# A change to a kernel

A Trainium2 kernel in Tile for eight cores. Each change is traced through the code before it is run; then its result is given, and at the end why.

## The inputs

From the reference program:

~~~python
kernel_name = 'mk_vit_tower_cls_d1_tok_img1024_r4_d35e48'
~~~

The reference program's inputs, by name, type and shape, before any split over the cores:

~~~text
x: bfloat16 [4, 512, 256, 4]
cls_tok: bfloat16 [1, 1, 256]
L0_tok_W0: bfloat16 [512, 256]
L0_tok_W1: bfloat16 [512, 256]
L0_tok_Wo: bfloat16 [256, 512]
L0_attn_Wq1: bfloat16 [256, 256]
L0_attn_Wq2: bfloat16 [256, 256]
L0_attn_Wk1: bfloat16 [256, 256]
L0_attn_Wk2: bfloat16 [256, 256]
L0_attn_Wv: bfloat16 [256, 512]
L0_attn_Wc: bfloat16 [512, 256]
L0_attn_lq1: bfloat16 [16, 16]
L0_attn_lk1: bfloat16 [16, 16]
L0_attn_lq2: bfloat16 [16, 16]
L0_attn_lk2: bfloat16 [16, 16]
L0_ffn_router_w: bfloat16 [64, 256]
L0_ffn_correction_bias: bfloat16 [64]
L0_ffn_up_w: bfloat16 [64, 256, 128]
L0_ffn_down_w: bfloat16 [64, 128, 256]
L0_ffn_shared_up_w: bfloat16 [256, 512]
L0_ffn_shared_down_w: bfloat16 [512, 256]
~~~

## The kernel

This version passes the check below. Parts that the changes do not touch are left out, as marked.

~~~python
import contextlib
import math
import ml_dtypes
import numpy as np
import concourse.bass as bass
import concourse.tile as tile
from concourse import mybir
BF = mybir.dt.bfloat16
F32 = mybir.dt.float32
ALU = mybir.AluOpType
ACTF = mybir.ActivationFunctionType
AX = mybir.AxisListType
LAMBDA_INIT = 0.8 - 0.6 * math.exp(-0.3 * (2 - 1))
LN_EPS = 1e-5
NEG = -1.0e30
BIGMASK = 3.0e38
SAFE = 40.0
BSCALE = 33.0
def input_shard_spec():
    return {"x": (("core_a", "core_b"), None, None, None)}
def _consts():
    ident = np.eye(128, dtype=np.float32)
# ... lines 23 to 34 left out
    st = np.concatenate([ident, aug, bdm.reshape(128, 256), eye32, hsel], axis=1)
    m1 = np.zeros((2, 128, 256), np.float32)
    mm = np.zeros((2, 128, 64), np.float32)
# ... lines 38 to 52 left out
    pt = np.concatenate([mm, m1], axis=2)
    rows = np.zeros((128, 129), np.float32)
# ... lines 55 to 58 left out
def kernel(tc, ins, outs):
    nc = tc.nc
    PE, ACT, DVE, POOL, SP = nc.tensor, nc.scalar, nc.vector, nc.gpsimd, nc.sync
    out = outs[0]
    mm = PE.matmul
# ... lines 64 to 69 left out
    with contextlib.ExitStack() as es:
        wp = es.enter_context(tc.sbuf_pool(name="wp", bufs=1))
        ps = es.enter_context(tc.psum_pool(name="ps", bufs=1))
        dr = es.enter_context(tc.tile_pool(name="dr", bufs=1, space=bass.MemoryType.DRAM))
        def PS(dtype=F32):
            return ps.tile([128, 2, 512 if dtype == F32 else 1024], dtype, tag="s", bufs=2, name="pss")
        def P1(shape, dtype=F32, tag="p", name="psx"):
            return ps.tile(shape, dtype, tag=tag, bufs=2 if tag == "p" else 1, name=name + tag)
        def W(shape, dtype, name, tag=None):
            return wp.tile(shape, dtype, name=name, tag=tag or name, bufs=1)
        stt = W([128, st_np.shape[1]], BF, "stt")
        ptt = W([128, pt_np.shape[2]], BF, "ptt")
        rows = W([128, 129], F32, "rows")
# ... lines 83 to 88 left out
        def xload(eng, H, o):
            p_ = par if o == 0 else 1 - par
            eng.dma_start(
                out=x_sb[:, 2 * H + o, :],
                in_=xv[bass.ds(p_, 1), 128 * H : 128 * H + 128, :].rearrange("o n f -> (o n) f"),
            )
# ... lines 95 to 138 left out
        ident = stt[:, 0:128]
# ... lines 140 to 152 left out
        wkp = W([128, 2, 8, 4, 32], BF, "wkp")
# ... lines 154 to 160 left out
        LI = 1.0 - LAMBDA_INIT
# ... lines 162 to 186 left out
        DVE.tensor_reduce(out=grm[:], in_=grs[:], axis=AX.X, op=ALU.max)
        pf = P1([1, 2, 128], BF, tag="m")
        for a in range(2):
            PE.transpose(out=pf[:, a, :], in_=grm[:, a : a + 1], identity=ident)
        fl = W([1, 2], F32, "fl")
        DVE.tensor_reduce(out=fl[:], in_=pf[:], axis=AX.X, op=ALU.max)
        fbb = W([1, 1], BF, "fbb")
        DVE.tensor_tensor(out=fbb[:], in0=fl[:, 0:1], in1=fl[:, 1:2], op=ALU.add)
        fli = W([1, 1], mybir.dt.int32, "fli")
        DVE.tensor_scalar(out=fli[:], in0=fbb[:], scalar1=SAFE / BSCALE, scalar2=None, op0=ALU.is_gt)
        pnb = P1([128, 1], tag="m")
        mm(out=pnb[:], lhsT=augr, rhs=fbb[:], start=True, stop=True)
        nb = W([128, 1], F32, "nb")
        DVE.tensor_copy(out=nb[:], in_=pnb[:])
# ... lines 201 to 203 left out
        w0t, w1t, xt = (wallt[:, i] for i in range(3))
        wot = W([128, 4, 256], BF, "wot")
        def ecopy(eng, o, i):
            if eng is ACT:
                ACT.copy(out=o, in_=i)
            else:
                DVE.tensor_copy(out=o, in_=i)
        xs = x_sb[:].rearrange("p j (d e) -> p j d e", e=4)
        pwt = PS(BF)[:].rearrange("p a (k t f) -> p a k t f", k=2, t=4)
        for a, wsrc in enumerate((w0, w1)):
            for kt in range(2):
                for t in range(4):
                    PE.transpose(out=pwt[:, a, kt, t, :], in_=wsrc[:, t, kt * 128 : kt * 128 + 128], identity=ident)
        for a in range(2):
            ACT.copy(out=wallt[:, a], in_=pwt[:, a].rearrange("p k t f -> p k (t f)"))
        def at(H, n, k=0):
            return slice(n * H + k, n * H + k + n) if isinstance(H, int) else bass.ds(n * H + k, n)
        def xtr(H):
            pt = P1([128, 2, 2, 128], BF)
            for o in range(2):
                for kt in range(2):
                    PE.transpose(out=pt[:, kt, o, :], in_=xs[:, slice(2 * H + o, 2 * H + o + 1) if isinstance(H, int) else bass.ds(2 * H + o, 1), kt * 128 : kt * 128 + 128, 0].rearrange("p o c -> p (o c)"), identity=ident)
            DVE.tensor_copy(out=xt[:, :, at(H, 256)], in_=pt[:].rearrange("p k j f -> p k (j f)"))
        hid = W([128, 4, 512], BF, "hid")
        grelu = W([128, 4, 512], BF, "grelu")
        def mlp(H):
            c = at(H, 256)
            for e2 in range(2):
                es_ = slice(2 * e2, 2 * e2 + 2)
                pgu = PS()[:].rearrange("p a (e c) -> p a e c", e=2)
                pg, pu = pgu[:, 0], pgu[:, 1]
                for w_, p_ in ((w0t, pg), (w1t, pu)):
                    for u in range(2):
                        et = 2 * e2 + u
                        for kt in range(2):
                            i_ = mm(out=p_[:, u, :], lhsT=w_[:, kt, et * 128 : et * 128 + 128], rhs=xt[:, kt, c], start=kt == 0, stop=kt == 1)
                            if u == 0 and kt == 0 and isinstance(H, int):
                                tc.keep_in_program_order(i_)
                ACT.activation(out=grelu[:, es_, c], in_=pg, func=ACTF.Relu)
                DVE.tensor_tensor(out=hid[:, es_, c], in0=pu, in1=grelu[:, es_, c], op=ALU.mult)
        def wotr():
            pt = P1([128, 4, 2, 128], BF)
            for et in range(4):
                for dt in range(2):
                    PE.transpose(out=pt[:, et, dt, :], in_=wo[:, dt, et * 128 : et * 128 + 128], identity=ident)
            for k, eng in enumerate((ACT, DVE)):
                ecopy(eng, wot[:, 2 * k : 2 * k + 2], pt[:, 2 * k : 2 * k + 2].rearrange("p e d f -> p e (d f)"))
        def rstd_from_var(dst, var, n, scale=1.0, bias=None):
            ACT.activation(out=dst, in_=var, func=ACTF.Ln, scale=scale, bias=(bias if bias is not None else eps_t)[0:n, :])
            ACT.activation(out=dst, in_=dst, func=ACTF.Exp, scale=-0.5)
        mhalf = W([128, 4], F32, "mhalf")
        POOL.memset(mhalf[:], -0.5)
        def rstd_pool(dst, var, n, eps):
            POOL.tensor_scalar(out=dst, in0=var, scalar1=eps, scalar2=None, op0=ALU.add)
            w_ = dst.shape[1]
            POOL.tensor_tensor(out=dst, in0=dst, in1=mhalf[0:n, 0:w_] if len(dst.shape) == 2 else mhalf[0:n, 0:w_].unsqueeze(2), op=ALU.pow)
        hnt = W([128, 2, 512], BF, "hnt")
        def lnh_a(H, x_=""):
            bn = W([128, 2, 6], F32, f"bn{x_ or H}")
            mv = W([128, 2, 2], F32, f"mv{x_ or H}")
            ph = P1([128, 2, 256])
            for o in range(2):
                for et in range(4):
                    hc = slice(256 * H + 128 * o, 256 * H + 128 * o + 128) if isinstance(H, int) else bass.ds(256 * H + 128 * o, 128)
                    mm(out=ph[:, o, :], lhsT=hid[:, et, hc], rhs=wot[:, et, :], start=et == 0, stop=et == 3)
                DVE.bn_stats(out=bn[:, o, :], in_=ph[:, o, :])
                DVE.bn_aggr(out=mv[:, o, :], in_=bn[:, o, :])
            return ph, mv
        def lnh_r(H, st, x_=""):
            ph, mv = st
            rs = W([128, 2, 1], F32, f"rs{x_ or H}")
            nb_ = W([128, 1], F32, f"nbb{x_ or H}")
            hn = wp.tile([128, 2, 256], BF, tag="hn", bufs=2, name="hnx")
            rstd_from_var(rs[:], mv[:, :, 1:2], 128)
            DVE.scalar_tensor_tensor(out=nb_[:], in0=mv[:, 1, 0:1], scalar=-1.0, in1=rs[:, 1, :], op0=ALU.mult, op1=ALU.mult)
            DVE.tensor_scalar(out=hn[:, 0, :], in0=ph[:, 0, :], scalar1=mv[:, 0, 0:1], scalar2=rs[:, 0, :], op0=ALU.subtract, op1=ALU.mult)
            ACT.activation(out=hn[:, 1, :], in_=ph[:, 1, :], func=ACTF.Identity, scale=rs[:, 1, :], bias=nb_[:])
            return hn
        def lnh_b(H, hn):
            pt = P1([128, 2, 2, 128], BF)
            for kt in range(2):
                for o in range(2):
                    PE.transpose(out=pt[:, kt, o, :], in_=hn[:, o, kt * 128 : kt * 128 + 128], identity=ident)
            for kt in range(2):
                ecopy(
                    (DVE, ACT)[kt],
                    hnt[:, kt, at(H, 256)].rearrange("p (a o i) -> p o a i", o=2, i=64),
                    pt[:, kt, :, :].rearrange("p o (a i) -> p o a i", i=64),
                )
        def lnh(H, x_=""):
            lnh_b(H, lnh_r(H, lnh_a(H, x_), x_))
        q2 = W([128, 8, 256], BF, "q2")
        hnt_own = hnt[:].rearrange("p k (j c) -> p k j c", c=128)[:, :, :, 0:64]
        def qproj(H, t4s=(0, 1)):
            for t4 in t4s:
                pq = P1([128, 4, 128])
                for u in range(4):
                    for kt in range(2):
                        mm(
                            out=pq[:, u, :].rearrange("p (j c) -> p j c", c=64),
                            lhsT=wqp[:, kt, 4 * t4 + u, :, :].rearrange("p a b -> p (a b)"),
                            rhs=hnt_own[:, kt, 2 * H : 2 * H + 2, :],
                            start=kt == 0,
                            stop=kt == 1,
                        )
                ts_ = slice(4 * t4, 4 * t4 + 4)
                o = q2[:, ts_, 128 * H : 128 * H + 128]
                DVE.scalar_tensor_tensor(out=o, in0=pq, scalar=0.25, in1=negm[:, ts_, 128 * H : 128 * H + 128], op0=ALU.mult, op1=ALU.add)
        def kproj(H, t4):
            pk2 = PS()[:].rearrange("p a (t c) -> p a t c", t=2)
            for a in range(2):
                pk = pk2[:, a]
                t0 = 4 * t4 + 2 * a
                for u in range(2):
                    for kt in range(2):
                        mm(
                            out=pk[:, u, :],
                            lhsT=wkp[:, kt, t0 + u, :, :].rearrange("p a b -> p (a b)"),
                            rhs=hnt[:, kt, 256 * H : 256 * H + 256],
                            start=kt == 0,
                            stop=kt == 1,
                        )
            for a in range(2):
                pk = pk2[:, a]
                t0 = 4 * t4 + 2 * a
                o = kt_sb[:, t0 : t0 + 2, 256 * H : 256 * H + 256]
                if a == 0:
                    ACT.activation(out=o, in_=pk, func=ACTF.Identity, bias=rows[:, 0:1])
                else:
                    DVE.tensor_scalar(out=o, in0=pk, scalar1=rows[:, 0:1], scalar2=None, op0=ALU.add)
        bnc = W([1, 6], F32, "bnc")
        mvc = W([1, 2], F32, "mvc")
        rsc = W([1, 1], F32, "rsc")
        hnc = W([1, 256], BF, "hnc")
        hnct = W([128, 2], BF, "hnct")
        bdk = W([128, 8, 32], BF, "bdk")
        def clskey():
            tc.keep_in_program_order(DVE.bn_stats(out=bnc[:], in_=cls[:]))
            DVE.bn_aggr(out=mvc[:], in_=bnc[:])
            rstd_from_var(rsc[:], mvc[:, 1:2], 1)
            DVE.tensor_scalar(out=hnc[:], in0=cls[:], scalar1=mvc[:, 0:1], scalar2=rsc[:], op0=ALU.subtract, op1=ALU.mult)
        def clskey_b(x_=""):
            pt = P1([128, 2, 2], BF, tag="m")
            for kt in range(2):
                PE.transpose(out=pt[:, kt, 0:1], in_=hnc[:, kt * 128 : kt * 128 + 128], identity=ident[0:1, 0:1])
            DVE.tensor_copy(out=hnct[:], in_=pt[:, :, 0])
            pkc = P1([128, 8], tag="m")
            for t in range(8):
                for kt in range(2):
                    mm(out=pkc[:, t : t + 1], lhsT=wkp[:, kt, t, :, :].rearrange("p a b -> p (a b)"), rhs=hnct[:, kt : kt + 1], start=kt == 0, stop=kt == 1)
            kcs = W([128, 8], F32, "kcs" + x_)
            DVE.tensor_scalar(out=kcs[:], in0=pkc[:], scalar1=rows[:, 0:1], scalar2=None, op0=ALU.add)
            DVE.tensor_tensor(
                out=bdk[:],
                in0=kcs[:].unsqueeze(2).broadcast_to([128, 8, 32]),
                in1=bdm.rearrange("p (t c) -> p t c", c=32),
                op=ALU.mult,
            )
        xtr(0)
        pz2 = PS()[:, 0]
        for _ in range(3):
            tc.keep_in_program_order(mm(out=pz2, lhsT=wz[:, 0:128], rhs=wz[:], start=True, stop=True))
        unsafe = nc.values_load(fli[0:1, 0:1], min_val=0, max_val=1)
        with tc.If(unsafe > 0):
# ... lines 368 to 378 left out
            with tc.For_i(0, 8) as t:
                pq = P1([128, 256])
                pk = P1([128, 512], tag="a")
                for kt in range(2):
                    wq_ = wqp[:, kt, bass.ds(t, 1), :, :].rearrange("p o a b -> p (o a b)")
                    mm(out=pq[:].rearrange("p (j c) -> p j c", c=64), lhsT=wq_, rhs=hnt_own[:, kt, :, :], start=kt == 0, stop=kt == 1)
                for kt in range(2):
                    wk_ = wkp[:, kt, bass.ds(t, 1), :, :].rearrange("p o a b -> p (o a b)")
                    mm(out=pk[:], lhsT=wk_, rhs=hnt[:, kt, :], start=kt == 0, stop=kt == 1)
                qf = W([128, 256], BF, "qf")
                kf = W([128, 512], BF, "kf", "xf")
                DVE.tensor_scalar(out=qf[:], in0=pq[:], scalar1=0.25, scalar2=None, op0=ALU.mult)
                ACT.copy(out=kf[:], in_=pk[:])
                for H in range(2):
                    psc = P1([128, 4], tag="m")
# ... lines 394 to 396 left out
                    for i in range(4):
                        p1 = P1([128, nk])
                        r_ = slice(32 * i, 32 * i + 32)
                        mm(out=p1[:], lhsT=qf[r_, H * 128 : H * 128 + 128], rhs=kf[r_, 0:nk], start=True, stop=False)
                        mm(out=p1[:, nk - 256 : nk], lhsT=ident, rhs=mask1, start=False, stop=True)
                        DVE.tensor_reduce(out=mx[:, H, bass.ds(4 * t + i, 1)], in_=p1[:], axis=AX.X, op=ALU.max)
            for H in range(2):
                DVE.tensor_tensor(out=mx[:, H, :], in0=mx[:, H, :], in1=scs[:, H, :], op=ALU.max)
                DVE.tensor_scalar(
                    out=maug[:, H, :, :, 16:17], in0=mx[:, H, :].rearrange("p (t i o) -> p t i o", i=4, o=1), scalar1=-1.0, scalar2=None, op0=ALU.mult
                )
            for t in range(8):
                pm = P1([128, 2, 128], BF)
                for H in range(2):
                    PE.transpose(out=pm[:, H, :], in_=maug[:, H, t, :, :].rearrange("p a b -> p (a b)"), identity=ident)
                DVE.tensor_copy(out=negm[:, t, :], in_=pm[:].rearrange("p a b -> p (a b)"))
        kt_sb = W([128, 8, 512], BF, "kt_sb", "kt8")
        mlp(0)
        wotr()
        xtr(1)
        rwt = W([128, 2, 64], BF, "rwt")
        def rwtr():
            ptw = P1([128, 2, 64], BF, tag="m")
            for kt in range(2):
                PE.transpose(out=ptw[:, kt, :], in_=rw[:, kt::2], identity=ident[0:64, 0:64])
            DVE.tensor_copy(out=rwt[:], in_=ptw[:])
        def psum_pool(dst, src, w, name):
            while w > 1:
                w //= 2
                o = dst if w == 1 else W([128, 2, 16, w], F32, f"{name}{w}", {16: "yt", 8: "h2"}.get(w, f"hs{w}"))[:]
                tc.keep_in_program_order(POOL.tensor_tensor(out=o, in0=src[:, :, :, 0:w], in1=src[:, :, :, w : 2 * w], op=ALU.add))
                src = o
        wv = W([128, 2, 512], BF, "wv")
        wvm = W([128, 2, 16], F32, "wvm")
        def vproj(H):
            pv = PS()
            for k in range(2):
                j = 2 * H + k
                for kt in range(2):
                    mm(out=pv[:, k, :], lhsT=hnt[:, kt, j * 128 : j * 128 + 128], rhs=wv[:, kt, :], start=kt == 0, stop=kt == 1)
            ACT.copy(out=va[:, 2 * H : 2 * H + 2, :, 0:32], in_=pv[:].rearrange("p k (h c) -> p k h c", c=32))
        lp = W([128, 2, 256], F32, "lp")
        ls = W([128, 2, 16], F32, "ls")
        le = W([128, 2, 16], F32, "le")
        nlam = W([128, 16], F32, "nlam")
        def lam():
            psum_pool(ls[:].unsqueeze(3), lp[:].rearrange("p s (h c) -> p s h c", c=16), 16, "lps")
            tc.keep_in_program_order(ACT.activation(out=le[:], in_=ls[:], func=ACTF.Exp))
            DVE.scalar_tensor_tensor(out=nlam[:], in0=le[:, 1, :], scalar=-LAMBDA_INIT, in1=le[:, 0, :], op0=ALU.add, op1=ALU.subtract)
        def clsval():
            pvc = P1([32, 512], tag="m")
            for kt in range(2):
                mm(out=pvc[:], lhsT=hnct[:, kt : kt + 1].broadcast_to([128, 32]), rhs=wv[:, kt, :], start=kt == 0, stop=kt == 1)
            vcs = W([32, 512], F32, "vcs", "wvn")
            ACT.copy(out=vcs[:], in_=pvc[:])
            for s in range(2):
                e_s = eye32.rearrange("p (h s) -> p h s", s=2)[:, :, s : s + 1]
                POOL.tensor_tensor(
                    out=bdv[0:32, :, s, 0:32],
                    in0=vcs[:].rearrange("p (h c) -> p h c", c=32),
                    in1=e_s.broadcast_to([32, 16, 32]),
                    op=ALU.mult,
                )
                POOL.tensor_copy(out=bdv[0:32, :, s, 32:33], in_=e_s)
        pT1s = [W([128, 2, 4, 512], BF, f"pTb{i}", tg) for i, tg in enumerate(("t8", "w8"))]
        for i in range(2):
            DVE.memset(pT1s[i][:, :, :, 0:64], 0.0)
        yt = W([128, 4, 258], BF, "yt")
        h2 = W([128, 3, 256], F32, "h2")
        bdv_f = bdv[:].rearrange("p h s c -> p (h s c)")
        pa = P1([128, 2, 256], tag="a")
        def clsscores(H):
            psc = P1([32, 128], tag="m")
            for t in range(8):
                mm(out=psc[:], lhsT=bdk[:, t, :], rhs=q2[:, t, 128 * H : 128 * H + 128], start=t == 0, stop=t == 7)
            ACT.activation(out=pct[0:32, 128 * H : 128 * H + 128], in_=psc[:], func=ACTF.Exp)
        def resid(H):
            for et in range(4):
                mm(
                    out=pa[:, H, :], lhsT=hid[:, et, H * 256 : H * 256 + 128], rhs=wot[:, et, :], start=(H == 0 and et == 0), stop=False, skip_group_check=True
                )
        def HT(n):
            H, tt = divmod(n, 4)
            return H, tt, (pT0s if H == 0 else pT1s)[tt % 2], 2 * H + 1
        def unit(n, k):
            H, tt, pT, nb_ = HT(n)
            nc_ = 64 + 128 * nb_
            s_ = PS()
            pr = k % 2
            us = (0, 1) if H == 0 else (k // 2,)
            off = 0
            for u in us:
                t = 2 * tt + u
                for j in (nb_,) + tuple(range(nb_)):
                    w_ = 64 if j == nb_ else 128
                    for e in range(2):
                        r_ = slice(32 * (2 * pr + e), 32 * (2 * pr + e) + 32)
                        mm(
                            out=s_[:, e, off : off + w_],
                            lhsT=kt_sb[r_, t, 128 * j : 128 * j + 128],
                            rhs=q2[r_, t, 128 * H + 128 - w_ : 128 * H + 128],
                            start=True,
                            stop=True,
                        )
                    off += w_
            if H == 0:
                ACT.activation(out=pT[:, 2 * pr : 2 * pr + 2, :, 64:256], in_=s_[:, :, 0 : 2 * nc_].rearrange("p s (t c) -> p s t c", t=2), func=ACTF.Exp)
            else:
                ACT.activation(out=pT[:, us[0], 2 * pr : 2 * pr + 2, 64:512], in_=s_[:, :, 0:nc_], func=ACTF.Exp)
        def mask(n, k, eng):
            H, tt, pT, nb_ = HT(n)
            if H == 0:
                dg = pT[:, 2 * k : 2 * k + 2].rearrange("p i t (g c) -> p (i t) g c", c=64)[:, :, 1:3, :]
            else:
                dg = pT[:, k].rearrange("p i (g c) -> p i g c", c=64)[:, :, 1::5, :]
            eng.tensor_tensor(out=dg, in0=dg, in1=mask01.unsqueeze(1).unsqueeze(1).broadcast_to([128, 4, 2, 64]), op=ALU.min)
        ST = [dict() for _ in range(8)]
        def pv(n):
            H, tt, pT, nb_ = HT(n)
            c = slice(128 * H, 128 * H + 128)
            ng = nb_ + 1
            py = P1([128, 2, 4, 33])
            ST[n]["py"] = py
            for u in range(2):
                t = 2 * tt + u
                mm(
                    out=py[:, u].rearrange("p s c -> p (s c)"), lhsT=pct[:, c], rhs=bdv_f[:, t * 132 : t * 132 + 132], start=u == 0, stop=False, skip_group_check=True
                )
            for u in range(2):
                for g in range(ng):
                    for i in range(4):
                        mm(
                            out=py[:, u, i, :],
                            lhsT=(pT[:, i, u] if H == 0 else pT[:, u, i])[:, 128 * ((g + 1) % ng) : 128 * ((g + 1) % ng) + 128],
                            rhs=va[:, g, 4 * tt + 2 * u + i // 2, :],
                            start=False,
                            stop=g == ng - 1,
                            skip_group_check=True,
                        )
        def comb(n):
            H, tt, pT, nb_ = HT(n)
            pyv = ST[n]["py"][:].rearrange("p t s c -> p (t s) c")
            rec = wp.tile([128, 8], F32, tag="rec", bufs=2, name="rec")
            DVE.reciprocal(out=rec[:], in_=pyv[:, :, 32])
            recv = rec[:].rearrange("p (h s) -> p h s", s=2)
            DVE.tensor_tensor(out=recv[:, :, 1], in0=recv[:, :, 1], in1=nlam[:, 4 * tt : 4 * tt + 4], op=ALU.mult)
            yn = wp.tile([128, 8, 32], F32, tag="yn", bufs=2, name="yn")
            DVE.tensor_tensor(out=yn[:], in0=pyv[:, :, 0:32], in1=rec[:].unsqueeze(2).broadcast_to([128, 8, 32]), op=ALU.mult)
            ynv = yn[:].rearrange("p (h s) c -> p h s c", s=2)
            y = wp.tile([128, 4, 32], F32, tag="ycur", bufs=3, name="ycur")
            DVE.tensor_tensor(out=y[:], in0=ynv[:, :, 0, :], in1=ynv[:, :, 1, :], op=ALU.add)
            sq = wp.tile([128, 4, 32], F32, tag="sq", bufs=2, name="sq")
            (DVE if n == 7 else POOL).tensor_tensor(out=sq[:], in0=y[:], in1=y[:], op=ALU.mult)
            ST[n]["y"], ST[n]["sq"] = y, sq
        def ssr(n):
            ss = wp.tile([128, 4], F32, tag="ss", bufs=3, name="ss")
            DVE.tensor_reduce(out=ss[:], in_=ST[n]["sq"][:], axis=AX.X, op=ALU.add)
            ST[n]["ss"] = ss
            if n < 7:
                rstd_pool(ss[:], ss[:], 128, 32.0 * LN_EPS)
        def ybf(n):
            ss, y = ST[n]["ss"], ST[n]["y"]
            if n == 7:
                rstd_from_var(ss[:], ss[:], 128, bias=epsh)
            yb = wp.tile([128, 4, 32], BF, tag="yb", bufs=3, name="yb")
            DVE.scalar_tensor_tensor(
                out=yb[:], in0=y[:], scalar=LI * math.sqrt(32.0), in1=ss[:].unsqueeze(2).broadcast_to([128, 4, 32]), op0=ALU.mult, op1=ALU.mult
            )
            ST[n]["yb"] = yb
        def trp(n):
            H, tt, pT, nb_ = HT(n)
            ptr = P1([128, 128], BF, tag="m")
            PE.transpose(out=ptr[:], in_=ST[n]["yb"][:].rearrange("p h c -> p (h c)"), identity=ident)
            DVE.tensor_copy(out=yt[:, tt, 128 * H : 128 * H + 128], in_=ptr[:])
        def wcm(n):
            H, tt, pT, nb_ = HT(n)
            mm(out=pa[:, H, :], lhsT=yt[:, tt, 128 * H : 128 * H + 128], rhs=wc[:, tt, :], start=False, stop=tt == 3, skip_group_check=True)
        cq = {}
        def clsq_a():
            pvt = P1([128, 4], tag="m")
            for ct in range(4):
                for kt in range(2):
                    mm(out=pvt[:, ct : ct + 1], lhsT=wv[:, kt, 128 * ct : 128 * ct + 128], rhs=hnct[:, kt : kt + 1], start=kt == 0, stop=kt == 1)
            nlt = W([128, 4, 4], F32, "nlt")
            DVE.tensor_tensor(
                out=nlt[:], in0=nlam[:].rearrange("p (a b) -> p a b", b=4), in1=hsel.unsqueeze(1).broadcast_to([128, 4, 4]), op=ALU.mult
            )
            ol = W([128, 4], F32, "ol")
            DVE.tensor_reduce(out=ol[:], in_=nlt[:], axis=AX.X, op=ALU.add)
            ycl = W([128, 4], F32, "ycl")
            DVE.scalar_tensor_tensor(out=ycl[:], in0=ol[:], scalar=1.0, in1=pvt[:], op0=ALU.add, op1=ALU.mult)
            sqc = W([128, 4], F32, "sqc")
            DVE.tensor_tensor(out=sqc[:], in0=ycl[:], in1=ycl[:], op=ALU.mult)
            cq["y"], cq["sq"] = ycl, sqc
        def clsq_b():
            ycl, sqc = cq["y"], cq["sq"]
            pvr = P1([128, 4], tag="m")
            mm(out=pvr[:], lhsT=ones32, rhs=sqc[:], start=True, stop=True)
            ssc = W([128, 4], F32, "ssc")
            rstd_from_var(ssc[:], pvr[:], 128)
            DVE.scalar_tensor_tensor(out=yt[:, :, 256:257], in0=ycl[:].unsqueeze(2), scalar=LI, in1=ssc[:].unsqueeze(2), op0=ALU.mult, op1=ALU.mult)
        def clsq_c():
            pc = P1([1, 256], tag="m")
            for ct in range(4):
                mm(out=pc[:], lhsT=yt[:, ct, 256:257], rhs=wc[:, ct, :], start=ct == 0, stop=ct == 3)
            DVE.tensor_tensor(out=h2[0:1, 2, :], in0=pc[:], in1=cls[:], op=ALU.add)
            ln2_a(2)
        NTS = (129, 128)
        xf = W([128, 3, 256], BF, "xf")
        xfts = [W([128, 2, 130], BF, f"xft{H}") for H in range(2)]
        def ln2_a(q):
            n = 128 if q < 2 else 1
            src = pa[:, q, :] if q < 2 else h2[0:1, 2, :]
            bn2 = W([128, 6], F32, f"bn2{q}")
            mv2 = W([128, 2], F32, f"mv2{q}")
            rs2 = W([128, 1], F32, f"rs2{q}")
            DVE.bn_stats(out=bn2[0:n, :], in_=src)
            DVE.bn_aggr(out=mv2[0:n, :], in_=bn2[0:n, :])
            rstd_from_var(rs2[0:n, :], mv2[0:n, 1:2], n)
            DVE.tensor_scalar(out=xf[0:n, q, :], in0=src, scalar1=mv2[0:n, 0:1], scalar2=rs2[0:n, :], op0=ALU.subtract, op1=ALU.mult)
        def ln2_b(H):
            pt = P1([128, 2, 130], BF, tag="m")
            for kt in range(2):
                PE.transpose(out=pt[:, kt, 0:128], in_=xf[:, H, kt::2], identity=ident)
                if H == 0:
                    PE.transpose(out=pt[:, kt, 128:129], in_=xf[0:1, 2, kt::2], identity=ident[0:1, 0:1])
            DVE.tensor_copy(out=xfts[H][:, :, 0 : NTS[H]], in_=pt[:, :, 0 : NTS[H]])
            ACT.copy(out=h2[:, H, :], in_=pa[:, H, :])
        BIG = -3.0e38
        cbss = [None, None]
        def route(H):
            nq = 2 - H
            xft = xfts[H]
            def lvl(shape, name, dtype=F32):
                return W(shape, dtype, f"{name}_{H}", "rt_" + name)
            ns = [128, 1][:nq]
            ee = lvl([128, nq, 64], "ee")
# ... lines 634 to 646 left out
            G = 8 * nq
# ... lines 648 to 672 left out
            DVE.tensor_tensor(
                out=msk[:].rearrange("p q (g e) -> p q g e", e=8),
                in0=sfc[:].rearrange("p q (g e) -> p q g e", e=8),
                in1=gm[:].unsqueeze(3).broadcast_to([128, nq, 8, 8]),
                op=ALU.mult,
            )
            yield
# ... lines 680 to 682 left out
            DVE.tensor_tensor(out=sel[:], in0=mr[:], in1=msk[:], op=ALU.not_equal)
            DVE.tensor_tensor(out=cw[:], in0=sel[:], in1=sc[:], op=ALU.mult)
            DVE.tensor_reduce(out=den[:, 0:nq], in_=cw[:], axis=AX.X, op=ALU.add)
            DVE.tensor_scalar(out=den[:, 0:nq], in0=den[:, 0:nq], scalar1=1e-20, scalar2=1.0 / 2.5, op0=ALU.add, op1=ALU.mult)
            DVE.reciprocal(out=den[:, 0:nq], in_=den[:, 0:nq])
            DVE.tensor_tensor(out=cbf[:], in0=cw[:], in1=den[:, 0:nq].unsqueeze(2).broadcast_to([128, nq, 64]), op=ALU.mult)
            ct_ps = P1([64, 130], BF, tag="m")
            for q in range(nq):
                n = ns[q]
                PE.transpose(out=ct_ps[:, q * 128 : q * 128 + n], in_=cbf[0:n, q, :], identity=ident[0:n, 0:n])
            ctb = lvl([64, 130], "ctb", BF)
            NT = NTS[H]
            DVE.tensor_copy(out=ctb[:, 0:NT], in_=ct_ps[:, 0:NT])
            cdr = dr.tile([64, NT], BF, name=f"cdr{H}")
            SP.dma_start(out=cdr[:], in_=ctb[:, 0:NT])
            cbs = []
            for g in range(4):
                cbg = wp.tile([128, 16, NT], BF, tag=("grelu", "wqp", "negm", "wkp")[g], bufs=1, name=f"cbg{H}")
# ... lines 701 to 705 left out
            cbss[H] = cbs
        psum_pool(wvm[:].unsqueeze(3), wvn[:].rearrange("p t (h c) -> p t h c", c=32), 32, "wvs")
        POOL.tensor_scalar(out=wvm[:], in0=wvm[:], scalar1=1.0 / 32, scalar2=None, op0=ALU.mult)
        for kt in range(2):
            POOL.tensor_tensor(
                out=wv[:, kt, :].rearrange("p (h c) -> p h c", c=32),
                in0=wvn[:, kt, :].rearrange("p (h c) -> p h c", c=32),
                in1=wvm[:, kt, :].unsqueeze(2).broadcast_to([128, 16, 32]),
                op=ALU.subtract,
            )
        POOL.tensor_tensor(out=lp[:, 0, :], in0=lam_in[:, 0, :], in1=lam_in[:, 1, :], op=ALU.mult)
        POOL.tensor_tensor(out=lp[:, 1, :], in0=lam_in[:, 2, :], in1=lam_in[:, 3, :], op=ALU.mult)
        def rplace(H, places):
            m = []
            for tg, n in places:
                t_ = W([128, n, 130 - 2 * H], BF, f"r{H}{tg}", tg)
                m += [(t_, k) for k in range(n)]
            return m
        rmap = [None, None]
        rmap[0] = rplace(0, (("pTa0", 12), ("pTa1", 12), ("t8", 24), ("w8", 20)))
        rmap[1] = rplace(1, (("qbd", 56), ("wallt", 12)))
        GU = (3, 4)
        def ups(H, g):
            NT = NTS[H]
            w_ = GU[H]
            e0 = 2 * w_ * g
            pu = PS()
            n = min(2 * w_, 68 - e0)
            for u in range(n):
                e = e0 + u
                for kt in range(2):
                    l = su[:, kt, e * 128 : e * 128 + 128] if e < 4 else wu[:, e - 4, kt * 128 : kt * 128 + 128]
                    c_ = NT * (u % w_)
                    mm(out=pu[:, u // w_, c_ : c_ + NT], lhsT=l, rhs=xfts[H][:, kt, 0:NT], start=kt == 0, stop=kt == 1)
            t_, k = rmap[H][e0]
            if n == 2 * w_:
                o = t_[:, k : k + n, 0:NT].rearrange("p (a u) c -> p a u c", a=2)
                ACT.activation(out=o, in_=pu[:, :, 0 : w_ * NT].rearrange("p a (u c) -> p a u c", c=NT), func=ACTF.Relu)
            else:
                assert n <= w_
                ACT.activation(out=t_[:, k : k + n, 0:NT], in_=pu[:, 0, 0 : n * NT].rearrange("p (u c) -> p u c", c=NT), func=ACTF.Relu)
        clskey()
        st0 = lnh_a(0)
        hn0 = lnh_r(0, st0)
        mlp(1)
        clskey_b()
        lnh_b(0, hn0)
        rwtr()
        ET = mybir.EngineType
        with tc.manual_schedule(engines={ET.PE, ET.Activation, ET.DVE, ET.Pool}):
            qproj(0, (0,))
            kproj(0, 0)
            qproj(0, (1,))
            unit(0, 0)
            st1 = lnh_a(1)
            unit(0, 1)
            clsval()
            kproj(0, 1)
            vproj(0)
            hn1 = lnh_r(1, st1)
            mask(0, 0, DVE)
            mask(0, 1, DVE)
            unit(1, 0)
            clsscores(0)
            lam()
            resid(0)
            unit(1, 1)
            lnh_b(1, hn1)
            pv(0)
            mask(1, 0, DVE)
            comb(0)
            mask(1, 1, DVE)
            clsq_a()
            qproj(1, (0, 1))
            ssr(0)
            for n in (2, 3):
                unit(n, 0)
                pv(n - 1)
                ybf(n - 2)
                unit(n, 1)
                mask(n, 0, DVE)
                comb(n - 1)
                trp(n - 2)
                mask(n, 1, DVE)
                ssr(n - 1)
                kproj(1, n - 2)
                wcm(n - 2)
                if n == 2:
                    clsq_b()
                else:
                    clsscores(1)
                    resid(1)
                    vproj(1)
            rt = None
            unit(4, 0)
            for n in (4, 5, 6, 7):
                unit(n, 1)
                if n > 4:
                    mask(n - 1, 1, DVE)
                pv(n - 1)
                if n != 5:
                    ybf(n - 2)
                unit(n, 2)
                comb(n - 1)
                if n != 5:
                    trp(n - 2)
                mask(n, 0, DVE)
                unit(n, 3)
                if n != 5:
                    wcm(n - 2)
                ssr(n - 1)
                if n == 4:
                    clsq_c()
                    ybf(3)
                    trp(3)
                elif n == 5:
                    ln2_a(0)
                elif n == 6:
                    ln2_b(0)
                    rt = route(0)
                    next(rt)
                else:
                    next(rt)
                if n < 7:
                    unit(n + 1, 0)
                if n == 4:
                    wcm(3)
            mask(7, 1, DVE)
            pv(7)
            ybf(6)
            comb(7)
            trp(6)
            ups(0, 0)
            ssr(7)
            ybf(7)
            wcm(6)
            ups(0, 1)
            trp(7)
            next(rt)
            ups(0, 2)
            wcm(7)
            for _ in rt:
                pass
            ln2_a(1)
            ups(0, 3)
            ups(0, 4)
            ln2_b(1)
        pos = [P1([128, 2, 130], tag="p", name="po") for _ in range(2)]
        def downs(H, g, cbs):
            NT = NTS[H]
            t_, k_ = rmap[H][4 * g]
            r = t_[:, k_ : k_ + 4, 0:NT]
            hh = wp.tile([128, 4, 130], BF, tag="hh", bufs=4, name="hh")
            if g == 0:
                DVE.tensor_tensor(out=hh[:, :, 0:NT], in0=r, in1=r, op=ALU.mult)
            else:
                k = 4 * g - 4
                tt = wp.tile([128, 4, 130], BF, tag="tt", bufs=2, name="tt")
                DVE.tensor_tensor(out=tt[:, :, 0:NT], in0=r, in1=cbs[k // 16][:, k % 16 : k % 16 + 4, :], op=ALU.mult)
                DVE.tensor_tensor(out=hh[:, :, 0:NT], in0=tt[:, :, 0:NT], in1=r, op=ALU.mult)
            for u in range(4):
                e = 4 * g + u
# ... lines 868 to 872 left out
        def tail(H):
            NT = NTS[H]
            ot = W([128, 2, 130], BF, f"ot{H}")
            ACT.copy(out=ot[:, :, 0:NT], in_=pos[H][:, :, 0:NT])
            fin = W([128, 256], BF, f"fin{H}")
            pt = P1([128, 2, 128], BF, tag="m")
            for dt in range(2):
                PE.transpose(out=pt[:, dt, :], in_=ot[:, dt, 0:128], identity=ident)
            DVE.tensor_tensor(out=fin[:], in0=pt[:].rearrange("p d f -> p (d f)"), in1=h2[:, H, :], op=ALU.add)
            with tc.collective(replica_groups=[list(range(8))], shared_outs=[every[:, H]], sems=1) as cc:
                (recv,) = cc.sems
# ... lines 884 to 888 left out
            if H == 0:
                finc = W([1, 256], BF, "finc")
                ptc = P1([1, 2, 128], BF, tag="m")
                for dt in range(2):
                    PE.transpose(out=ptc[:, dt, :], in_=ot[:, dt, 128:129], identity=ident)
                DVE.tensor_tensor(out=finc[:], in0=ptc[:].rearrange("p d f -> p (d f)"), in1=h2[0:1, 2, :], op=ALU.add)
                SP.dma_start(out=out[:, 0, :], in_=finc[:].unsqueeze(1).broadcast_to([1, 4, 256]))
        cb0 = cbss[0]
        for _ in route(1):
# ... lines 898 to 913 left out
~~~

## The check

Each version is built for the chip and then run in the instruction-level simulator with its race detector on. The run must end, and the outputs must be finite and agree with the reference within bounds. A version can fail by a data race, a semaphore race, a deadlock, NaN or inf, wrong values, a read of memory that it has not written, or a refusal by the build. The simulator fills memory that was never written with NaN and refuses most reads of bytes that still belong to an earlier tile. Tile gives a tile its slot at its first write; tiles of one tag take their slots in the order in which the code first writes them, while other ready work may be reordered; a deadlock over slots is found when the kernel is built.

## Change 1, to the kernel above

~~~diff
--- before.py
+++ after.py
@@ -259,37 +259,36 @@
             POOL.tensor_tensor(out=dst, in0=dst, in1=mhalf[0:n, 0:w_] if len(dst.shape) == 2 else mhalf[0:n, 0:w_].unsqueeze(2), op=ALU.pow)
         hnt = W([128, 2, 512], BF, "hnt")
         def lnh_a(H, x_=""):
-            bn = W([128, 2, 6], F32, f"bn{x_ or H}")
-            mv = W([128, 2, 2], F32, f"mv{x_ or H}")
-            ph = P1([128, 2, 256])
+            st = []
             for o in range(2):
+                bn = W([128, 6], F32, f"bn{x_ or H}{o}")
+                mv = W([128, 2], F32, f"mv{x_ or H}{o}")
+                ph = P1([128, 256])
                 for et in range(4):
                     hc = slice(256 * H + 128 * o, 256 * H + 128 * o + 128) if isinstance(H, int) else bass.ds(256 * H + 128 * o, 128)
-                    mm(out=ph[:, o, :], lhsT=hid[:, et, hc], rhs=wot[:, et, :], start=et == 0, stop=et == 3)
-                DVE.bn_stats(out=bn[:, o, :], in_=ph[:, o, :])
-                DVE.bn_aggr(out=mv[:, o, :], in_=bn[:, o, :])
-            return ph, mv
+                    mm(out=ph[:], lhsT=hid[:, et, hc], rhs=wot[:, et, :], start=et == 0, stop=et == 3)
+                DVE.bn_stats(out=bn[:], in_=ph[:])
+                DVE.bn_aggr(out=mv[:], in_=bn[:])
+                st.append((ph, mv))
+            return st
         def lnh_r(H, st, x_=""):
-            ph, mv = st
-            rs = W([128, 2, 1], F32, f"rs{x_ or H}")
+            hn = wp.tile([128, 2, 256], BF, tag="hn", bufs=2, name="hnx")
+            rss = [W([128, 1], F32, f"rs{x_ or H}{o}") for o in range(2)]
             nb_ = W([128, 1], F32, f"nbb{x_ or H}")
-            hn = wp.tile([128, 2, 256], BF, tag="hn", bufs=2, name="hnx")
-            rstd_from_var(rs[:], mv[:, :, 1:2], 128)
-            DVE.scalar_tensor_tensor(out=nb_[:], in0=mv[:, 1, 0:1], scalar=-1.0, in1=rs[:, 1, :], op0=ALU.mult, op1=ALU.mult)
-            DVE.tensor_scalar(out=hn[:, 0, :], in0=ph[:, 0, :], scalar1=mv[:, 0, 0:1], scalar2=rs[:, 0, :], op0=ALU.subtract, op1=ALU.mult)
-            ACT.activation(out=hn[:, 1, :], in_=ph[:, 1, :], func=ACTF.Identity, scale=rs[:, 1, :], bias=nb_[:])
+            for o in range(2):
+                rstd_from_var(rss[o][:], st[o][1][:, 1:2], 128)
+            (ph0, mv0), (ph1, mv1) = st
+            DVE.tensor_scalar(out=hn[:, 0, :], in0=ph0[:], scalar1=mv0[:, 0:1], scalar2=rss[0][:], op0=ALU.subtract, op1=ALU.mult)
+            DVE.scalar_tensor_tensor(out=nb_[:], in0=mv1[:, 0:1], scalar=-1.0, in1=rss[1][:], op0=ALU.mult, op1=ALU.mult)
+            ACT.activation(out=hn[:, 1, :], in_=ph1[:], func=ACTF.Identity, scale=rss[1][:], bias=nb_[:])
             return hn
         def lnh_b(H, hn):
-            pt = P1([128, 2, 2, 128], BF)
-            for kt in range(2):
-                for o in range(2):
-                    PE.transpose(out=pt[:, kt, o, :], in_=hn[:, o, kt * 128 : kt * 128 + 128], identity=ident)
-            for kt in range(2):
-                ecopy(
-                    (DVE, ACT)[kt],
-                    hnt[:, kt, at(H, 256)].rearrange("p (a o i) -> p o a i", o=2, i=64),
-                    pt[:, kt, :, :].rearrange("p o (a i) -> p o a i", i=64),
-                )
+            ho = hnt[:, :, at(H, 256)].rearrange("p k (a o i) -> p k o a i", o=2, i=64)
+            for o in range(2):
+                pt = P1([128, 2, 128], BF)
+                for kt in range(2):
+                    PE.transpose(out=pt[:, kt, :], in_=hn[:, o, kt * 128 : kt * 128 + 128], identity=ident)
+                ecopy((DVE, ACT)[o], ho[:, :, o], pt[:].rearrange("p k (a i) -> p k a i", i=64))
         def lnh(H, x_=""):
             lnh_b(H, lnh_r(H, lnh_a(H, x_), x_))
         q2 = W([128, 8, 256], BF, "q2")
@@ -309,28 +308,23 @@
                 ts_ = slice(4 * t4, 4 * t4 + 4)
                 o = q2[:, ts_, 128 * H : 128 * H + 128]
                 DVE.scalar_tensor_tensor(out=o, in0=pq, scalar=0.25, in1=negm[:, ts_, 128 * H : 128 * H + 128], op0=ALU.mult, op1=ALU.add)
-        def kproj(H, t4):
-            pk2 = PS()[:].rearrange("p a (t c) -> p a t c", t=2)
-            for a in range(2):
-                pk = pk2[:, a]
-                t0 = 4 * t4 + 2 * a
+        def kproj(H, *t2s):
+            for t2 in t2s:
+                pk = P1([128, 2, 256])
                 for u in range(2):
                     for kt in range(2):
                         mm(
                             out=pk[:, u, :],
-                            lhsT=wkp[:, kt, t0 + u, :, :].rearrange("p a b -> p (a b)"),
+                            lhsT=wkp[:, kt, 2 * t2 + u, :, :].rearrange("p a b -> p (a b)"),
                             rhs=hnt[:, kt, 256 * H : 256 * H + 256],
                             start=kt == 0,
                             stop=kt == 1,
                         )
-            for a in range(2):
-                pk = pk2[:, a]
-                t0 = 4 * t4 + 2 * a
-                o = kt_sb[:, t0 : t0 + 2, 256 * H : 256 * H + 256]
-                if a == 0:
-                    ACT.activation(out=o, in_=pk, func=ACTF.Identity, bias=rows[:, 0:1])
+                o = kt_sb[:, 2 * t2 : 2 * t2 + 2, 256 * H : 256 * H + 256]
+                if t2 % 2 == 0:
+                    ACT.activation(out=o, in_=pk[:], func=ACTF.Identity, bias=rows[:, 0:1])
                 else:
-                    DVE.tensor_scalar(out=o, in0=pk, scalar1=rows[:, 0:1], scalar2=None, op0=ALU.add)
+                    DVE.tensor_scalar(out=o, in0=pk[:], scalar1=rows[:, 0:1], scalar2=None, op0=ALU.add)
         bnc = W([1, 6], F32, "bnc")
         mvc = W([1, 2], F32, "mvc")
         rsc = W([1, 1], F32, "rsc")
@@ -439,8 +433,8 @@
         ls = W([128, 2, 16], F32, "ls")
         le = W([128, 2, 16], F32, "le")
         nlam = W([128, 16], F32, "nlam")
+        psum_pool(ls[:].unsqueeze(3), lp[:].rearrange("p s (h c) -> p s h c", c=16), 16, "lps")
         def lam():
-            psum_pool(ls[:].unsqueeze(3), lp[:].rearrange("p s (h c) -> p s h c", c=16), 16, "lps")
             tc.keep_in_program_order(ACT.activation(out=le[:], in_=ls[:], func=ACTF.Exp))
             DVE.scalar_tensor_tensor(out=nlam[:], in0=le[:, 1, :], scalar=-LAMBDA_INIT, in1=le[:, 0, :], op0=ALU.add, op1=ALU.subtract)
         def clsval():
@@ -552,11 +546,11 @@
             ss = wp.tile([128, 4], F32, tag="ss", bufs=3, name="ss")
             DVE.tensor_reduce(out=ss[:], in_=ST[n]["sq"][:], axis=AX.X, op=ALU.add)
             ST[n]["ss"] = ss
-            if n < 7:
+            if 4 <= n < 7:
                 rstd_pool(ss[:], ss[:], 128, 32.0 * LN_EPS)
         def ybf(n):
             ss, y = ST[n]["ss"], ST[n]["y"]
-            if n == 7:
+            if not 4 <= n < 7:
                 rstd_from_var(ss[:], ss[:], 128, bias=epsh)
             yb = wp.tile([128, 4, 32], BF, tag="yb", bufs=3, name="yb")
             DVE.scalar_tensor_tensor(
@@ -754,70 +748,67 @@
         ET = mybir.EngineType
         with tc.manual_schedule(engines={ET.PE, ET.Activation, ET.DVE, ET.Pool}):
             qproj(0, (0,))
-            kproj(0, 0)
-            qproj(0, (1,))
+            kproj(0, 0, 1)
             unit(0, 0)
             st1 = lnh_a(1)
+            lam()
             unit(0, 1)
+            qproj(0, (1,))
             clsval()
-            kproj(0, 1)
+            unit(1, 0)
+            mask(0, 0, DVE)
+            hn1 = lnh_r(1, st1)
             vproj(0)
-            hn1 = lnh_r(1, st1)
-            mask(0, 0, DVE)
+            clsscores(0)
             mask(0, 1, DVE)
-            unit(1, 0)
-            clsscores(0)
-            lam()
-            resid(0)
             unit(1, 1)
             lnh_b(1, hn1)
+            kproj(0, 2)
             pv(0)
             mask(1, 0, DVE)
+            kproj(0, 3)
             comb(0)
             mask(1, 1, DVE)
             clsq_a()
-            qproj(1, (0, 1))
+            qproj(1, (0,))
             ssr(0)
             for n in (2, 3):
                 unit(n, 0)
                 pv(n - 1)
-                ybf(n - 2)
                 unit(n, 1)
                 mask(n, 0, DVE)
                 comb(n - 1)
+                ybf(n - 2)
+                mask(n, 1, DVE)
+                kproj(1, n - 2)
+                ssr(n - 1)
                 trp(n - 2)
-                mask(n, 1, DVE)
-                ssr(n - 1)
-                kproj(1, n - 2)
-                wcm(n - 2)
                 if n == 2:
                     clsq_b()
+                    resid(0)
+                    qproj(1, (1,))
                 else:
                     clsscores(1)
-                    resid(1)
                     vproj(1)
-            rt = None
+                wcm(n - 2)
             unit(4, 0)
             for n in (4, 5, 6, 7):
                 unit(n, 1)
                 if n > 4:
                     mask(n - 1, 1, DVE)
                 pv(n - 1)
-                if n != 5:
-                    ybf(n - 2)
+                ybf(n - 2)
                 unit(n, 2)
+                trp(n - 2)
                 comb(n - 1)
-                if n != 5:
-                    trp(n - 2)
                 mask(n, 0, DVE)
+                wcm(n - 2)
                 unit(n, 3)
-                if n != 5:
-                    wcm(n - 2)
                 ssr(n - 1)
                 if n == 4:
+                    resid(1)
                     clsq_c()
-                    ybf(3)
-                    trp(3)
+                    kproj(1, 2, 3)
                 elif n == 5:
                     ln2_a(0)
                 elif n == 6:
@@ -828,8 +819,6 @@
                     next(rt)
                 if n < 7:
                     unit(n + 1, 0)
-                if n == 4:
-                    wcm(3)
             mask(7, 1, DVE)
             pv(7)
             ybf(6)
~~~

### Trace

1. The hunks, in the diff's order.
   - `lnh_a`: one `[128, 2, 256]` tile of tag "p" becomes two `[128, 256]` tiles. `bn` and `mv` become one tile per `o`.
   - `lnh_r`: takes the list `st`, uses one `rs` tile per `o`, and reorders the DVE work.
   - `lnh_b`: two "p" tiles, each evacuated by one engine.
   - `kproj`: moves from tag "s" to tag "p", one tile per `t2`.
   - `psum_pool(ls..., lp...)`: moves from the body of `lam()` to the point just after `nlam` is made.
   - `ssr`/`ybf`: the POOL rstd now serves only n = 4..6; ACT serves the others.
   - The manual schedule: `lam`, `qproj(0, (1,))`, `kproj`, `resid`, `qproj(1, ...)`, `trp`, `wcm` and `ybf` move.

2. Shapes in `lnh_a`. Each `ph` is 256 fp32, which is 1 KiB and fits one bank. The group has start at et 0 and stop at et 3. `bn` of `[128, 6]` takes `bn_stats`, and `mv` of `[128, 2]` takes `bn_aggr`. The names `bn00`, `bn01`, `bn10`, `bn11` are distinct. The growth in bytes is small. Nothing wrong in this hunk taken alone.

3. `lnh_r`. `rstd_from_var(rss[o][:], st[o][1][:, 1:2], 128)` reads a `[128, 1]` variance and writes a `[128, 1]` tile. `nb_` is -mean1 * rs1, written before the ACT Identity reads it. ACT computes rs1 * ph1 + nb_, the same formula as before. DVE takes one PSUM operand with two `[128, 1]` fp32 pointer scalars, which the Trainium skill's VectorE page allows, since both share a dtype. Correct.

4. `lnh_b`. For o = 0, `ho[:, :, 0]` has dims p, k, a, i with a = 2, i = 64. The source `pt` viewed "p k (a i)" has the same 2, 2, 64. The old code wrote `hnt[kt]` at position a·128 + o·64 + i from `pt[kt, o, a·64 + i]`; the new code writes the same positions. Two "p" tiles are used, each with its reader right after. Equivalent.

5. `kproj`. For t2 = 0 the output is kt_sb t 0..1 by ACT; for t2 = 1, t 2..3 by DVE; t2 = 2 and 3 give t 4..7. `pk` is 2·256 fp32 = 2 KiB, one bank. All four t2 values appear for H = 0: `kproj(0, 0, 1)`, `kproj(0, 2)`, `kproj(0, 3)`. For H = 1: n = 2 and 3 give t2 0 and 1, and `kproj(1, 2, 3)` comes at n = 4. `unit(4)` needs t 0..1, `unit(5)` t 2..3, and `unit(6, 0)`, issued at the end of trip n = 5, needs t 4..5. All come after their writes.

6. The moved `psum_pool`. Who writes `lp` before it is read? The printed order is `lp = W([128, 2, 256], F32, "lp")`, then `ls`, `le`, `nlam`, then the new call with source `lp[:].rearrange(...)`. This call is not in a function; it runs on the spot. On its first trip w = 8, so POOL issues `in0=src[:, :, :, 0:8], in1=src[:, :, :, 8:16]`, both on `lp`.

7. The writers of `lp` are `POOL.tensor_tensor(out=lp[:, 0, :], in0=lam_in[:, 0, :], ...)` and the same for `lp[:, 1, :]`. They stand far below, after `def route` and after the `wv` subtraction, at the top level. Before the change the sum ran when `lam()` was called inside the manual schedule, later than both writes. Could a left-out line write `lp`? The tile is created four lines above the new call and no line is left out between. So no writer precedes the read in program order.

8. Could a dependency reverse that order? Dependencies are built from accesses in the order traced, so a read traced first becomes a write-after-read against the later multiply, not the other way. The tile gets its slot at its first write, so at this read `lp` has no slot or holds bytes nobody wrote for it. This happens on every schedule.

9. The manual schedule and tag "p". `st1 = lnh_a(1)` now fills two "p" tiles, and `bufs=2 if tag == "p"`. Does anything ask for a third before `lnh_r(1, st1)`? `lam()` takes none and `unit(0, 1)` uses "s". Then `qproj(0, (1,))` makes `pq = P1([128, 4, 128])`, tag "p". Its slot comes free only after `lnh_r` reads `ph0` on DVE, or `ph1` on ACT. With DVE in code order, the `scalar_tensor_tensor` reading `pq` stands before that `tensor_scalar`, and it needs PE's matmuls into `pq`. PE waits on the slot and DVE waits on PE: a cycle. ACT cannot free `ph1` either: its rstd stands behind the Exp of `unit(1, 0)`, whose matmuls stand behind `qproj` on PE. This second fault is a slot deadlock, provided the manual block keeps code order on those engines, as its name suggests.

10. The accumulation in `pa`. `resid(0)` moves to trip n = 2, before `wcm(0)`, so its first matmul with start still opens the bank. `resid(1)` comes at n = 4 without start, before `wcm(4)` at n = 6. The PSUM page of the Trainium skill says a write without `first_mm` overwrites where the bit is clear, so H = 1's columns start clean. `ln2_a(0)` at n = 5 follows `wcm(3)` of the same trip. Order holds.

11. `ssr`/`ybf`. For n = 0..3 and 7, ACT does Ln with `bias=epsh`, then Exp scaled by -0.5. The definition of `epsh` is left out; it already served n = 7 on the same kind of sum. `ybf(n)` follows `ssr(n)` throughout, and `trp` follows `ybf`. Three "ss" slots suffice, since at most two are live.

12. Weighing. Two faults remain. The read of `lp` is met at the top level while the code is traced, ahead of the manual block, and it holds on every schedule. The slot cycle of step 9 would surface only when those later instructions are scheduled. The forecast is a failure by a read of `lp` before anything has written it, with the "p" slot deadlock as the next candidate if the builder orders its checks otherwise.

Verdict before the run: it reads memory that it has not written, or goes out of bounds (chance of passing: 3 in 100).

### Result

The version deadlocked.

~~~text
concourse.bass_interp.DeadlockException: Deadlock detected!
Tile every_1713 (needed by I-2237, InstRemoteDMABroadcastHostgenTriggerAnt from kernel.py::871) is waiting for a slot of tag 'kt8' of pool 'wp' (bufs=1); all of that tag's slots are held by kt_sb_521.
Tile psxp_761 (needed by I-762, InstMatmult from kernel.py::301) is waiting for a slot of tag 'p' of pool 'ps' (bufs=2); all of that tag's slots are held by psxp_733, psxp_742.
If the tiles on a line above must be live at the same time, raise bufs= for their tag or give some of them another tag.
Core 0, ins I-763, InstMatmult from kernel.py::301 deadlocked waiting for instruction I-762, InstMatmult from kernel.py::301 to start in instruction I-763
Core 0, ins I-764, InstMatmult from kernel.py::301 deadlocked waiting for instruction I-763, InstMatmult from kernel.py::301 to start in instruction I-764
Core 0, ins I-768, InstMatmult from kernel.py::301 deadlocked waiting for instruction I-763, InstMatmult from kernels/tile_own_1
~~~

## Trying a fix

Step 9 found it: psxp_733 and psxp_742 are the two `lnh_a(1)` tiles, psxp_761 the `pq` that I-762 needs. `kt8` follows; the message is cut. `qproj(0, (1,))` must follow `lnh_r`. The `ls` sum of steps 6-8 must follow both `lp` writes.

~~~diff
--- before.py
+++ after.py
@@ -434,5 +434,4 @@
         le = W([128, 2, 16], F32, "le")
         nlam = W([128, 16], F32, "nlam")
-        psum_pool(ls[:].unsqueeze(3), lp[:].rearrange("p s (h c) -> p s h c", c=16), 16, "lps")
         def lam():
             tc.keep_in_program_order(ACT.activation(out=le[:], in_=ls[:], func=ACTF.Exp))
@@ -710,4 +709,5 @@
         POOL.tensor_tensor(out=lp[:, 0, :], in0=lam_in[:, 0, :], in1=lam_in[:, 1, :], op=ALU.mult)
         POOL.tensor_tensor(out=lp[:, 1, :], in0=lam_in[:, 2, :], in1=lam_in[:, 3, :], op=ALU.mult)
+        psum_pool(ls[:].unsqueeze(3), lp[:].rearrange("p s (h c) -> p s h c", c=16), 16, "lps")
         def rplace(H, places):
             m = []
@@ -754,9 +754,9 @@
             lam()
             unit(0, 1)
-            qproj(0, (1,))
             clsval()
             unit(1, 0)
             mask(0, 0, DVE)
             hn1 = lnh_r(1, st1)
+            qproj(0, (1,))
             vproj(0)
             clsscores(0)
~~~

The readers of both `ph` tiles now stand ahead of `pq` on ACT and DVE, and none needs a later matmul. `clsscores(0)` and `unit(2, 0)` still follow the write of `q2`. The sum reads a written `lp`, outside the manual block, and takes tag "h2" before `h2` is written. No tile is added. The remaining risk is a fault that the deadlock hid, perhaps over left-out lines; a pass is likelier. Chance of passing: 84 in 100.

The patched version passed the check.

The run confirms that both moves together pass; the patched version was not run on a chip. It cures the slot cycle by order alone: `qproj(0, (1,))` now stands behind `unit(1, 0)` and `lnh_r(1, st1)`. The sentence above that it must follow `lnh_r` is too strict: by the code, just before `st1 = lnh_a(1)` would serve too. The move of the `ls` sum was not tested alone, so the run does not prove that it was needed.

## Why change 1 failed

The rule is in `bufs=2 if tag == "p"`: a third live tile of the tag waits until a holder's last reader is done, and inside the manual block the code order of PE, ACT and DVE is held. Before the change `lnh_a(1)` filled one "p" tile, so a slot stayed free, and `qproj(0, (1,))` stood ahead of it. The cycle needs both the split and the move. The second fault has its own rule: a version can fail by a read of memory that it has not written. While the sum stood inside `lam()`, both writes of `lp` came first.

On a chip. The build stops while the instructions are being ordered, so no program exists and nothing reaches a chip.

The trace in hindsight. Step 9 traced the cycle rightly; step 12 ranked it second. The ranking assumed that the read of `lp` in step 6 would be met first, "at the top level while the code is traced". That is the false step: the message names I-2237, traced long after that read, so tracing went past it. By the check as stated, a slot deadlock is found when the kernel is built, while the NaN fill of unwritten memory acts in the simulator, which runs a built program. The build ended at the slots, so the simulator never reached the read.

Steps 6 to 8 still hold for the failing version: the call sits above both `POOL.tensor_tensor(out=lp[:, ...])` writes. What its failure would have been was not run. The patched version has the call directly below them, so it lacks the fault.

Step 5 has one false detail: `unit(6, 0)` does not need t 4..5. Each H = 1 call of `unit` takes one t, `us = (k // 2,)`, so it reads t = 4, and t = 5 is first read by `unit(6, 2)`. Its conclusion on order is unaffected.

To carry over. When a change splits a tile in two or moves a request for its tag, count the tag's live tiles against its `bufs` between the first write and the last reader of both halves, in the fixed order of each engine. Rank a slot cycle above an uninitialised read that stands before its tile's writes, because the build meets it first.
